# A change to a kernel

A Trainium2 kernel in raw Bass. Each change is traced through the code before it is run; then its result is given, and at the end why.

## The inputs

From the reference program:

~~~python
kernel_name = 'mk_decoder_preln_d2_seqx_r8_f68a12'
~~~

The reference program's inputs, by name, type and shape:

~~~text
x: float32 [32, 64, 256]
ctx_512: float32 [32, 64, 64]
L0_attn_W_Q: float32 [16, 256, 128]
L0_attn_W_K: float32 [16, 256, 128]
L0_attn_W_V: float32 [16, 256, 128]
L0_attn_W_O: float32 [16, 128, 256]
L0_attn_b_Q: float32 [16, 128]
L0_attn_b_K: float32 [16, 128]
L0_attn_b_V: float32 [16, 128]
L0_attn_b_O: float32 [256]
L0_ffn_ln1_w: float32 [256]
L0_ffn_ln2_w: float32 [256]
L0_ffn_Wq: float32 [256, 256]
L0_ffn_Wk: float32 [256, 256]
L0_ffn_Wv: float32 [256, 256]
L0_ffn_Wo: float32 [256, 256]
L0_ffn_A: float32 [256, 16]
L0_ffn_B: float32 [16, 1024]
L0_ffn_W_in_base: float32 [1024, 256]
L0_ffn_W_up_base: float32 [1024, 256]
L0_ffn_W_down: float32 [256, 1024]
L1_attn_W_mem: float32 [256, 288]
L1_attn_conv_k: float32 [4, 1, 288]
L1_attn_W_q: float32 [256, 512]
L1_attn_theta: float32 [1, 1, 32, 8, 8]
L1_attn_decay_slopes: float32 [28]
L1_attn_anchor_slopes: float32 [4]
L1_attn_score_scale: float32 [32]
L1_attn_W_re: float32 [32, 8, 48]
L1_attn_W_im: float32 [32, 8, 48]
L1_attn_norm_scale: float32 [1, 1, 32, 8]
L1_attn_W_out: float32 [768, 256]
L1_xattn_q_norm_w: float32 [256]
L1_xattn_k_norm_w: float32 [64]
L1_xattn_w_out: float32 [256, 256]
L1_ffn_gate_W_packed: int32 [2048, 128]
L1_ffn_gate_scales: float32 [2048, 8]
L1_ffn_up_W_packed: int32 [2048, 128]
L1_ffn_up_scales: float32 [2048, 8]
L1_ffn_down_W_packed: int32 [256, 1024]
L1_ffn_down_scales: float32 [256, 64]
~~~

## The kernel

This version passes the check below. Parts that the changes do not touch are left out, as marked.

~~~python
from contextlib import ExitStack
# ... lines 2 to 8 stand in the diff
F32R = mybir.dt.float32r
I32 = mybir.dt.int32
AX_X = mybir.AxisListType.X
P = 128
B, S, D = 32, 64, 256
TOK = B * S
NT = TOK // P
NC = D // P
EPS_LN = 1e-5
BIG = 3.0e38
def constant_columns():
# ... lines 20 to 23 left out
    at, out = 0, {}
# ... lines 25 to 28 left out
def constants():
    cols, width = constant_columns()
    c = np.zeros((P, width), np.float32)
    def put(name, a):
        at, n = cols[name]
# ... lines 34 to 37 left out
    seen = np.arange(S)[None, :] <= (p % S)[:, None]
# ... lines 39 to 59 left out
def run_steps(eng, n, parts, unroll=2, head=None):
    last = max(lag for _, lag in parts)
    if head is None:
        head = unroll * (1 + -(-(last + 2) // unroll))
    turns = (n - head) // unroll
    if turns < 2:
        head, turns = n + last, 0
    def step(s):
        for part, lag in parts:
# ... lines 69 to 74 left out
    with eng.Fori(0, turns) as r:
        for j in range(unroll):
            for part, lag in parts:
                at = head + j - lag
# ... lines 79 to 87 left out
class Core:
    def __init__(self, nc, ctx, ins):
        self.nc, self.ins, self.ctx = nc, ins, ctx
        self.cols, width = constant_columns()
        self.x = ctx.enter_context(nc.sbuf_tensor("x_rows", [P, NT, D], F32))
        self.const = ctx.enter_context(nc.sbuf_tensor("const", [P, width], F32))
        self.stats = ctx.enter_context(nc.sbuf_tensor("x_stats", [P, NT, 6], F32))
        self.stats_ready = False
        self.early_keys = nc.dram_tensor("early_keys", (P, NT * D), F32, kind="Internal").ap()
        self.early_tables = nc.dram_tensor("early_tables", (P, 2 * D), F32, kind="Internal").ap()
        self.early_values = nc.dram_tensor("early_values", (P, NT * 2 * 4 * 2 * 17), F32, kind="Internal").ap()
        self.stored_weights = nc.dram_tensor("stored_weights", (PIECES, P, 6 * D), F32, kind="Internal").ap()
    def c(self, name, rows=P):
        at, n = self.cols[name]
        return self.const[0:rows, at:at + n]
class Room:
    used = []
    kept = None
    def __init__(self, nc, ctx, tag):
        self.nc, self.ctx, self.tag = nc, ctx, tag
    def sb(self, name, shape, dt=F32):
        return self.ctx.enter_context(self.nc.sbuf_tensor(f"{self.tag}_{name}", shape, dt))
    def ps(self, name, shape):
        return self.ctx.enter_context(self.nc.psum_tensor(f"{self.tag}_{name}", shape, F32))
    def sems(self, *names):
        made = [Room.kept.enter_context(self.nc.semaphore(f"{self.tag}_{n}")) for n in names]
        Room.used += made
        return made
# ... lines 116 to 118 left out
        Room.kept, Room.used = ctx, []
# ... lines 120 to 129 left out
def token_stats(core, mv, rstd, tag, rms_eps=None, factor=None, prefetch=None, beside=None):
    nc = core.nc
    with ExitStack() as ctx:
        room = Room(nc, ctx, tag)
        stats, ready = core.stats, core.stats_ready
        core.stats_ready = False
# ... lines 136 to 180 left out
def split_tokens(core, parts, mv, factor, tag, column_step=1, beside=None):
    nc = core.nc
    with ExitStack() as ctx:
        room = Room(nc, ctx, tag)
        xn = room.sb("xn", [P, 4, D])
        turned = room.ps("turned", [P, 4, 512])
        xn_done, turned_done, high_done, low_done = room.sems("xn_done", "turned_done", "high_done", "low_done")
# ... lines 188 to 224 left out
def stage_L0_attention(core):
    nc, ins = core.nc, core.ins
    H, E = 16, 128
    G = 4
    TG = NT // G
    U = H * G
    SCALE = float(1.0 / np.sqrt(np.float32(E)))
    with ExitStack() as octx:
        oroom = Room(nc, octx, "s1")
        xnT = oroom.sb("xnT", [P, 2, NC, NT, P], F32R)
        mv = oroom.sb("mv", [P, NT, 2])
        rstd = oroom.sb("rstd", [P, NT])
# ... lines 237 to 244 left out
        w_in, bias_in = (w_in0, w_in1), (bias_in0, bias_in1)
# ... lines 246 to 271 left out
        with ExitStack() as ctx:
# ... lines 273 to 283 left out
            zT = room.sb("zT", [P, 2, TG * P], F32R)
# ... lines 285 to 313 left out
            def _(pe):
                def weights(slot, part, m, c):
                    return w_parts[:, slot, part, m, c * E:(c + 1) * E]
# ... lines 317 to 346 left out
                def scores(u, rnd, k):
# ... lines 348 to 350 left out
                    for t in range(TG):
                        for b in range(2):
                            at = t * P + b * S
# ... lines 354 to 381 left out
            def _(act):
# ... lines 383 to 397 left out
                def exponent(u, rnd, k):
                    act.wait_ge(shifted, u + 1)
                    nc.scalar.activation(ex[:, :, :], sc[:, :, :], ACT.Exp, scale=SCALE).then_inc(exped, 1)
                def probT_copy(u, rnd, k):
                    act.wait_ge(pT_full, u + 1)
                    nc.scalar.activation(probT[:, :], pT_ps[:, :], ACT.Copy).then_inc(pT_out, 1)
# ... lines 404 to 408 left out
                    def part(u, rnd, k):
                        if k >= G:
                            return
                        act.wait_ge(v_full, u + k + half + 1)
                        nc.scalar.activation(v[:, k, 2 * half:2 * half + 2, :, :],
                                             v_ps[:, :].rearrange("p (t h e) -> p t h e", t=2, h=2), ACT.Copy) \
                            .then_inc(v_out, 1)
# ... lines 416 to 436 left out
            def _(dve):
                nc.vector.memset(prob[:, :, :], 0.0).then_inc(zeroed, 1)
                dve.wait_ge(zeroed, 1)
# ... lines 440 to 442 left out
                last.then_inc(zeroed, 1)
                dve.wait_ge(zeroed, 2)
                def z_low_part(u, rnd, k):
                    dve.wait_ge(z_high, u + 1)
                    nc.vector.scalar_tensor_tensor(out=zT[:, 1, :], in0=z_ps[:, :], scalar=bias[:, k // G, 2:3],
                                                   in1=zT[:, 0, :], op0=ALU.add, op1=ALU.subtract).then_inc(z_low, 1)
                def shift(u, rnd, k):
# ... lines 450 to 456 left out
                    nc.vector.tensor_tensor(sc[:, :, :], sc[:, :, :], mx[:, :].unsqueeze(2).to_broadcast([P, TG, S]),
                                            ALU.subtract).then_inc(shifted, 1)
                def add_out(u, rnd, k):
# ... lines 460 to 464 left out
                    if isinstance(u, int) and u >= U - G:
                        dve.wait_ge(o_out, u + 1)
                        for t in range(t0, t0 + TG):
                            nc.vector.bn_stats(core.stats[:, t, :], core.x[:, t, :])
                def normalise(u, rnd, k):
                    dve.wait_ge(exped, u + 1)
                    nc.vector.tensor_reduce(sm[:, :], ex[:, :, :], AX_X, ALU.add).then_inc(summed, 1)
# ... lines 472 to 474 left out
                    for b in range(2):
                        rows = slice(b * S, (b + 1) * S)
                        last = nc.vector.tensor_tensor(prob[rows, :, b * S:(b + 1) * S], ex[rows, :, :],
                                                       rs[rows, :].unsqueeze(2).to_broadcast([S, TG, S]), ALU.mult)
                    last.then_inc(prob_done, 1)
# ... lines 480 to 486 stand in the diff
    PAIRS = HEADS // 2
    U = 2 * NT
    CHUNK = 4
    SCALE = float(1.0 / np.sqrt(8.0))
    with ExitStack() as octx:
        oroom = Room(nc, octx, "s2")
        mv = oroom.sb("mv", [P, NT, 2])
        rstd = oroom.sb("rstd", [P, NT])
# ... lines 495 to 497 left out
        loads = oroom.sems("in0", "in1", "in2", "in3")
        (zeroed,) = oroom.sems("zeroed")
        def load_context(sp, first=0, last=1):
            for n in range(first, last):
                tiles = slice(n * CHUNK, (n + 1) * CHUNK)
                sp.dma_start(krep[:, tiles, :, :, :].rearrange("p t r b s -> p t (r b s)"),
                             ins["ctx_rep4"][tiles, :, :].rearrange("t p n -> p t n")).then_inc(loads[n], 16)
                sp.dma_start(vrow[:, tiles, :, :].rearrange("p t b d -> p (t b d)"),
                             ins["ctx_values"][:, 2 * n * CHUNK * S:2 * (n + 1) * CHUNK * S]).then_inc(loads[n], 16)
        def ones_column(pool):
            nc.gpsimd.tensor_copy(vbd[:, :, :, :, :, E].rearrange("p k b v h -> p (k b v) h"),
                                  core.c("half2").unsqueeze(1).to_broadcast([P, 4 * KV, 2])).then_inc(zeroed, 1)
        token_stats(core, mv, rstd, "s2n", prefetch=load_context, beside=ones_column)
        with ExitStack() as ctx:
# ... lines 512 to 525 left out
            (xn_done, x_full, x_out, kbd_done, vbd_done, s_full, maxed, shifted, exped, pT_full, pT_out, o_full,
             inverted, att_done, added) = room.sems(
                "xn_done", "x_full", "x_out", "kbd_done", "vbd_done", "s_full", "maxed", "shifted", "exped",
                "pT_full", "pT_out", "o_full", "inverted", "att_done", "added")
            block = ctx.enter_context(nc.Block())
            def scores_of():
                return s_ps[:, :, 0:GQ * S].rearrange("p m (g s) -> p m g s", s=S)
            def attended_of():
                return o_ps[:, 0:HEADS * (E + 1)].rearrange("p (h e) -> p h e", e=E + 1)
# ... lines 535 to 540 stand in the diff
                def operands(u, rnd, n):
                    i, r, k = u // 2, u % 2, u // 2 % 2
                    if r:
                        return
                    wait(pool, x_full, i - 1)
                    nc.gpsimd.tensor_scalar(xn[:, k, :], core.x[:, i, :], mv[:, i, 0:1], rstd[:, i:i + 1],
                                            ALU.subtract, ALU.mult).then_inc(xn_done, 1)
                    pool.wait_ge(loads[i // CHUNK], 32)
# ... lines 549 to 555 left out
                def values(u, rnd, n):
# ... lines 557 to 566 left out
                def add(u, rnd, n):
                    i, r = u // 2, u % 2
                    cols = slice(r * P, (r + 1) * P)
# ... lines 570 to 576 stand in the diff
                    dve.wait_ge(s_full, u + 1)
                    nc.vector.tensor_reduce(mx[:, :].rearrange("p (m g) -> p m g", m=4), scores_of(), AX_X, ALU.max) \
                        .then_inc(maxed, 1)
                    dve.wait_ge(maxed, u + 1)
                    wait(dve, exped, u)
                    nc.vector.tensor_tensor(
                        sc[:, :, :].rearrange("p (m g) s -> p m g s", m=4), scores_of(),
                        mx[:, :].rearrange("p (m g) -> p m g", m=4).unsqueeze(3).to_broadcast([P, 4, GQ, S]),
                        ALU.subtract).then_inc(shifted, 1)
                def attended(u, rnd, n):
                    dve.wait_ge(o_full, u + 1)
                    nc.vector.reciprocal(rs[:, :].unsqueeze(2), attended_of()[:, :, E:E + 1]).then_inc(inverted, 1)
                    dve.wait_ge(inverted, u + 1)
                    wait(dve, added, u - 1)
                    nc.vector.tensor_tensor(att[:, u % 2, :].rearrange("p (h e) -> p h e", e=E),
# ... lines 592 to 598 stand in the diff
                    act.wait_ge(shifted, u + 1)
                    wait(act, pT_full, 2 * (u - 1))
                    nc.scalar.activation(ex[:, u % 2, :, :], sc[:, :, :], ACT.Exp, scale=SCALE).then_inc(exped, 1)
                def probT_copy(half):
                    def part(u, rnd, n):
                        act.wait_ge(pT_full, 2 * u + half + 1)
                        wait(act, o_full, u - 1)
                        nc.scalar.activation(probT[:, u % 2, 4 * half:4 * half + 4, :],
                                             pT_ps[:, half, :].rearrange("p (n q) -> p n q", q=P), ACT.Copy) \
                            .then_inc(pT_out, 1)
                    return part
                def xT_copy(u, rnd, n):
                    i, r, k = u // 2, u % 2, u // 2 % 2
                    if r:
                        return
                    act.wait_ge(x_full, i + 1)
# ... lines 615 to 621 stand in the diff
                pe.wait_ge(zeroed, 1)
                def keep_busy(first, later):
                    def part(u, rnd, n):
                        if not isinstance(u, int) or u > 1:
                            return
                        for _ in range(later if u else first):
                            nc.tensor.matmul(o_ps[:, :], core.c("ident"), core.c("age"), start=True, stop=True)
# ... lines 629 to 639 left out
                def scores(u, rnd, n):
# ... lines 641 to 644 left out
                    for b in range(2):
                        for m in range(4):
                            rows = slice(32 * m, 32 * m + 32)
# ... lines 648 to 653 left out
                    def part(u, rnd, n):
                        pe.wait_ge(exped, u + 1)
                        wait(pe, pT_out, 2 * u - 1 + half)
                        for m in range(4):
                            pair = half * 4 + m
                            last = nc.tensor.transpose(pT_ps[:, half, m * P:(m + 1) * P],
                                                       ex[:, u % 2, 2 * pair:2 * pair + 2, :]
                                                       .rearrange("p h s -> p (h s)"), core.c("ident"))
                        last.then_inc(pT_full, 1)
# ... lines 663 to 683 left out
def attention16(core, mode, tag, mv, rstd, factor, w, zT=None, mT=None, beside=None, prefetch=None):
    nc, ins = core.nc, core.ins
    own = mode == "ffn"
    H, E, R = 16, 16, 16
    PAIRS = H // 2
    EO = E + 1
    AT_ONCE = 2 if own else 1
    with ExitStack() as ctx:
        room = Room(nc, ctx, tag)
# ... lines 693 to 739 left out
        def _(dve):
# ... lines 741 to 745 left out
                nc.vector.scalar_tensor_tensor(out=w["shift"][:, :], in0=mv[:, :, 0], scalar=-1.0, in1=factor[:, :],
                                               op0=ALU.mult, op1=ALU.mult).then_inc(masks, 1)
            def attended(i, rnd, k):
# ... lines 749 to 756 left out
            def shift(i, rnd, k):
# ... lines 758 to 767 left out
            def spread_values(i, rnd, k):
                dve.wait_ge(v_full, i + 1)
                wait(dve, o_full, i - 2)
                for half in range(2):
                    rows = slice(half * S, (half + 1) * S)
# ... lines 773 to 776 left out
            def finish(i, rnd, k):
# ... lines 778 to 781 left out
                else:
                    dve.wait_ge(f_full, i + 1)
                    nc.vector.tensor_tensor(core.x[:, i, :], core.x[:, i, :], f_rows, ALU.add).then_inc(f_out, 1)
            def gather_stats(i, rnd, k):
                dve.wait_ge(f_out, i + 1)
                nc.vector.bn_stats(core.stats[:, i, :], core.x[:, i, :])
# ... lines 788 to 790 left out
        def _(pool):
            if own:
                nc.gpsimd.memset(vbd[:, :, :, :, :, :], 0.0).then_inc(zeroed, 1)
                pool.wait_ge(zeroed, 1)
                nc.gpsimd.tensor_copy(vbd[:, :, :, :, :, E].rearrange("p k b n h -> p (k b n) h"),
                                      core.c("half2").unsqueeze(1).to_broadcast([P, 6 * PAIRS, 2])) \
                    .then_inc(zeroed, 1)
            def residual(i, rnd, k):
                nc.gpsimd.tensor_scalar(yt[:, i % 2, :], core.x[:, i, :], mv[:, i, 0:1], rstd[:, i:i + 1],
                                        ALU.subtract, ALU.mult).then_inc(y_done, 1)
# ... lines 801 to 803 left out
            def rope(i, rnd, k):
# ... lines 805 to 815 left out
                nc.gpsimd.tensor_tensor(q_rows[:, i % 2, :], q_rows[:, i % 2, :], turned[:, i % 2, :], ALU.add) \
                    .then_inc(roped, 1)
            if not own:
# ... lines 819 to 825 stand in the diff
                wait(act, roped, i - 1)
                nc.scalar.activation(yt[:, i % 2, :], core.x[:, i, :], ACT.Identity, bias=w["shift"][:, i:i + 1],
                                     scale=factor[:, i:i + 1]).then_inc(normed, 1)
            def q_copy(n, k):
                nc.scalar.activation(qT[:, k, :, :], qk_ps[:, 0:NC * AT_ONCE * P].rearrange("p (c q) -> p c q", c=NC),
                                     ACT.Copy).then_inc(q_out, 1)
            def k_copy(n, k, at):
                rows = qk_ps[:, at:at + NC * AT_ONCE * P].rearrange("p (g s) -> p g s", s=S)
                for h in range(2):
                    last = nc.scalar.activation(kbd[:, k, :, :, h, :].rearrange("p c b s -> p (c b) s"), rows,
                                                ACT.Identity, scale=core.c("blk16")[:, h:h + 1])
                last.then_inc(k_out, 1)
            def operands(i, rnd, k):
# ... lines 839 to 849 left out
            def exponent(i, rnd, k):
                act.wait_ge(shifted, i + 1)
                wait(act, pT_full, 2 * (i - 1))
                nc.scalar.activation(ex[:, i % 2, :, :], sc[:, :, :], ACT.Exp, scale=0.25).then_inc(exped, 1)
            def probT_copy(half):
                def part(i, rnd, k):
                    act.wait_ge(pT_full, 2 * i + half + 1)
                    wait(act, o_full, i)
                    nc.scalar.activation(probT[:, half, :, :], pT_ps[:, :].rearrange("p (b q) -> p b q", q=P),
                                         ACT.Copy).then_inc(pT_out, 1)
                return part
            def attT_copy(i, rnd, k):
                act.wait_ge(aT_full, i + 1)
                wait(act, f_full, i)
                nc.scalar.activation(attT[:, :, :], aT_ps.rearrange("p (c q) -> p c q", c=NC), ACT.Copy) \
                    .then_inc(aT_out, 1)
            def tanh(i, rnd, k):
# ... lines 867 to 880 stand in the diff
        @block.tensor
        def _(pe):
            pe.wait_ge(masks, 2)
            if not own:
                pe.wait_ge(w["loaded"], 64)
# ... lines 886 to 901 left out
            def project_values(i, rnd, k):
                wait(pe, vbd_done, i)
                wait(pe, aT_out, i - 3)
                wv = w["wv"].rearrange("p c (n h e) -> p c h n e", h=2, e=E)
# ... lines 906 to 925 left out
            def scores(i, rnd, k):
# ... lines 927 to 933 left out
                for c in range(NC):
                    for b in range(2):
                        for j in range(4):
                            rows = slice(32 * j, 32 * j + 32)
                            at = n * P + b * S
# ... lines 939 to 944 left out
                def part(i, rnd, k):
                    pe.wait_ge(exped, i + 1)
                    wait(pe, pT_out, 2 * i + half)
                    for m in range(PAIRS // 2):
                        n = half * PAIRS // 2 + m
                        last = nc.tensor.transpose(pT_ps[:, m * P:(m + 1) * P],
                                                   ex[:, i % 2, 2 * n:2 * n + 2, :].rearrange("p h s -> p (h s)"),
                                                   core.c("ident"))
                    last.then_inc(pT_full, 1)
# ... lines 954 to 994 left out
                        last = nc.tensor.matmul(f_rows, attT[:, c, :], w["wo"][:, c, :],
                                                start=(c == 0), stop=(c == NC - 1))
# ... lines 997 to 1003 left out
def feed_forward(core, tag, zT, gate_w, up_w, down_w, F, kind, mod=None, ready=None, stats=False, early=None):
    nc = core.nc
    FC = F // P
    G = 4
    TG = NT // G
    U = G * FC
    with ExitStack() as ctx:
        room = Room(nc, ctx, tag)
# ... lines 1012 to 1017 left out
        g_full, u_full, acted, hid_done, high_done, low_done, used, o_out = room.sems(
            "g_full", "u_full", "acted", "hid_done", "high_done", "low_done", "used", "o_out")
# ... lines 1020 to 1026 left out
            def part(u, rnd, f):
                if not isinstance(u, int) or u % 2 or u >= 2 * G:
                    return
                g = u // 2
                mT, m_rows, _ = mod
                R, tiles = mT.shape[0], slice(g * TG, (g + 1) * TG)
                if engine_is_scalar:
                    for at in (0, 64):
                        nc.scalar.activation(m_rows[at:at + R, tiles, :], mT[:, tiles, :], ACT.Copy).then_inc(m_high, 1)
                else:
                    eng.wait_ge(m_high, 2 * (g + 1))
                    nc.vector.tensor_tensor(m_rows[32:32 + R, tiles, :], mT[:, tiles, :], m_rows[0:R, tiles, :],
                                            ALU.subtract).then_inc(m_low, 1)
# ... lines 1040 to 1117 left out
class EarlyKeys:
    H, KV, E = 16, 4, 16
    W = KV * E
    def __init__(self, core, room, w):
        nc = core.nc
        self.nc, self.core, self.ins = nc, core, core.ins
        W, E, KV = self.W, self.E, self.KV
        def floats(name):
            return w[name][:, :, :].rearrange("p c n -> p (c n)")
        def rows(flat):
            return flat.rearrange("p (t d) -> p t d", d=W)
        n = NT * W
        self.raw, self.rot = rows(floats("in")[:, 0:n]), rows(floats("in")[:, n:2 * n])
# ... lines 1131 to 1136 left out
        at = D + W + 2 * D
        self.ss, self.root, self.inv = (rest[:, at + j * NT:at + (j + 1) * NT] for j in range(3))
        self.values = floats("down")[:, 0:2 * n].rearrange("p (t b d) -> p t b d", b=2, d=W)
        self.vbd = room.sb("vbd", [P, NT, 2, KV, 2, E + 1])
        self.loaded, self.step_done, self.rooted, self.v_done, self.stored = room.sems(
            "loaded", "step_done", "rooted", "v_done", "stored")
    def sync(self, sp):
        ins, core = self.ins, self.core
# ... lines 1145 to 1157 left out
    def vector(self, u, rnd, f):
        if not isinstance(u, int):
            return
        nc, core, dve = self.nc, self.core, self.nc.vector
        H, KV, E, W = self.H, self.KV, self.E, self.W
# ... lines 1163 to 1185 left out
        elif u in (8, 9):
# ... lines 1187 to 1196 left out
        elif u == 11:
            dve.wait_ge(done, 8)
            nc.vector.tensor_tensor(self.kn, self.kn, self.rot, ALU.add).then_inc(done, 1)
        elif u in (12, 13):
# ... lines 1201 to 1204 left out
        elif u in (15, 16, 17, 18):
# ... lines 1206 to 1215 left out
    def scalar(self, u, rnd, f):
        if not isinstance(u, int) or u != 4:
            return
        self.nc.scalar.wait_ge(self.step_done, 2)
        self.nc.scalar.activation(self.root, self.ss, ACT.Sqrt, bias=self.core.c("eps_rms5"), scale=1.0 / self.W) \
            .then_inc(self.rooted, 1)
    def gpsimd(self, u, rnd, f):
        if not isinstance(u, int) or u not in (4, 8):
            return
        nc, core, pool = self.nc, self.core, self.nc.gpsimd
        KV, E = self.KV, self.E
        if u == 4:
            pool.wait_ge(self.loaded, 64)
            nc.gpsimd.tensor_tensor(
                self.vbd[:, :, :, :, :, 0:E].rearrange("p t b v h e -> p (t b v) h e"),
                self.values.rearrange("p t b (v e) -> p (t b v) e", e=E).unsqueeze(2)
                .to_broadcast([P, NT * 2 * KV, 2, E]),
                core.c("half2").unsqueeze(1).unsqueeze(3).to_broadcast([P, NT * 2 * KV, 2, E]), ALU.mult) \
                .then_inc(self.v_done, 1)
        else:
# ... lines 1236 to 1242 stand in the diff
        room = Room(nc, ctx, "s3")
        mv = room.sb("mv", [P, NT, 2])
        rstd = room.sb("rstd", [P, NT])
        factor = room.sb("factor", [P, NT])
        zT = room.sb("zT", [P, 2, NC, NT, P], F32R)
        mT = room.sb("mT", [R, NT, P])
        w = {"wv": room.sb("wv", [P, NC, D])}
# ... lines 1250 to 1265 stand in the diff
                w[n] = sroom.sb(n, [P, NC, D])
            w["A"] = sroom.sb("A", [P, NC, R])
            a2 = sroom.sb("a2", [P, NC, P])
# ... lines 1269 to 1289 stand in the diff
                for ci in range(NC):
                    for co in range(NC):
                        last = nc.tensor.matmul(wa_ps[:, ci, 0:R], w["wo"][:, co, ci * P:(ci + 1) * P],
                                                w["A"][:, co, :], start=(co == 0), stop=(co == NC - 1))
                last.then_inc(wa_full, 1)
                pe.wait_ge(a2_low, 1)
                for g in range(4):
                    for c in range(NC):
                        for pw, pz in PARTS:
                            last = nc.tensor.matmul(m_ps[:, g, :], a2_parts[:, pw, c, :],
                                                    zT[:, pz, c, g * 4:(g + 1) * 4, :].rearrange("p t q -> p (t q)"),
# ... lines 1301 to 1304 left out
            def _(pool):
                nc.gpsimd.memset(a2[:, :, :], 0.0).then_inc(a2_zeroed, 1)
            @block.scalar
            def _(act):
                act.wait_ge(w_in, ALL)
                for n, dst in (("wq", "q_parts"), ("wk", "k_parts")):
                    for c in range(NC):
                        nc.scalar.activation(w[dst][:, 0, c, :], w[n][:, c, :], ACT.Identity,
                                             scale=ln[:, 0, c:c + 1]).then_inc(q_high, 1)
                act.wait_ge(a2_done, NC)
                nc.scalar.activation(a2_parts[:, 0, :, :], a2[:, :, :], ACT.Copy).then_inc(a2_high, 1)
                for g in range(4):
                    act.wait_ge(m_full, g + 1)
                    nc.scalar.activation(mT[:, g * 4:(g + 1) * 4, :].rearrange("r t q -> r (t q)"), m_ps[0:R, g, :],
                                         ACT.Copy)
            @block.vector
            def _(dve):
                dve.wait_ge(w_in, ALL)
                dve.wait_ge(a2_zeroed, 1)
# ... lines 1324 to 1376 stand in the diff
    MEM = K * H
    TAPS = 4
    QW = KQ * H * M * 2
    GROUPS, TG = 4, NT // 4
# ... lines 1381 to 1384 left out
    UNITS = 2 * NT
    ROUND = 12582912.0
    TWO_PI = 6.2831845
    with ExitStack() as octx:
        oroom = Room(nc, octx, "s4")
        mv = oroom.sb("mv", [P, NT, 2])
        rstd = oroom.sb("rstd", [P, NT])
# ... lines 1392 to 1399 left out
        norm = oroom.sb("norm", [P, 2])
        w_bd = oroom.sb("w_bd", [P, 2, 2, 8, Y])
        w_out = oroom.sb("w_out", [P, 6, D])
        w2_in, w_ready = oroom.sems("w2_in", "w_ready")
        LOADS2 = 16 * 5
        with ExitStack() as ctx:
# ... lines 1406 to 1413 left out
            w_in, part_done = room.sems("w_in", "part_done")
            LOADS = 16 * 5
            x_in, ab, e, u1, lnu, t, ri, prod, mx0, slope, neg, scl = (small[:, n:n + 1] for n in range(12))
            def load_weights(sp):
                sp.dma_start(w_mem[:, :, :], ins["L1_attn_W_mem"].rearrange("(c p) n -> p c n", p=P)) \
                    .then_inc(w_in, 16)
                sp.dma_start(w_q[:, :, :], ins["L1_attn_W_q"].rearrange("(c p) n -> p c n", p=P)).then_inc(w_in, 16)
# ... lines 1421 to 1627 left out
                    def part(u, i, half):
                        dve.wait_ge(rounded, 2 * u + n_ + 1)
                        wait(dve, abs_done, u - 1)
                        nc.vector.scalar_tensor_tensor(
                            out=frac[:, half, n_ * 512:(n_ + 1) * 512], in0=whole[:, n_ * 512:(n_ + 1) * 512],
                            scalar=ROUND, in1=turns_ps[:, :], op0=ALU.subtract, op1=ALU.subtract) \
                            .then_inc(frac_done, 1)
                        if isinstance(u, int) and u == 1 and n_ == 1:
                            nc.vector.reciprocal(inv_den[:, :, :], den[:, :, :]).then_inc(inverted, 1)
                    return part
                def products(n_):
                    def part(u, i, half):
                        wait(dve, red_done, u - 1)
                        dve.wait_ge(c_full, 2 * u + n_ + 1)
                        src = c_ps[:, n_, :].rearrange("p (g k c) -> p g k c", g=2, k=8)
                        for part, dst, at in ((0, with_re, n_), (1, with_im, 1 - n_)):
                            last = nc.vector.tensor_tensor(
                                dst[:, half, at, :].rearrange("p (g k c) -> p g k c", g=2, k=8), src,
                                q_view(i, half, part), ALU.mult)
                        last.then_inc(prod_done, 1)
# ... lines 1648 to 1698 left out
                    def part(u, i, half):
                        act.wait_ge(turned, 2 * u + n_ + 1)
                        nc.scalar.activation(whole[:, n_ * 512:(n_ + 1) * 512], turns_ps[:, :], ACT.Identity,
                                             bias=core.c("round")).then_inc(rounded, 1)
# ... lines 1703 to 1734 left out
                    def part(u, i, half):
                        wait(pe, frac_done, 2 * u + n_)
                        nc.tensor.matmul(turns_ps[:, :], zc[:, half, bass.ds(i * P, P)],
                                         theta_bd[:, half, n_ * 64:(n_ + 1) * 64, :].rearrange("p c m -> p (c m)"),
                                         start=True, stop=True).then_inc(turned, 1)
                    return part
                def running_sums(n_):
                    def part(u, i, half):
                        pe.wait_ge(pcs_done, u + 1)
                        wait(pe, prod_done, 2 * u - 1 + n_)
                        for b in range(N // 512):
                            last = nc.tensor.matmul(c_ps[:, n_, b * 512:(b + 1) * 512], core.c("tri"),
                                                    pcs[:, half, n_, b * 512:(b + 1) * 512], start=True, stop=True)
                        last.then_inc(c_full, 1)
# ... lines 1749 to 1787 left out
def stage_L1_cross(core, prefetch):
    nc, ins = core.nc, core.ins
    KV, E = 4, 16
    W = KV * E
    with ExitStack() as ctx:
        room = Room(nc, ctx, "s5")
        mv = room.sb("mv", [P, NT, 2])
        rstd = room.sb("rstd", [P, NT])
        factor = room.sb("factor", [P, NT])
        keys = room.sb("keys", [P, NT, D])
        tables = room.sb("tables", [P, 2, D])
        shift = room.sb("shift", [P, NT])
        wo = room.sb("wo", [P, NC, D])
        vbd = room.sb("vbd", [P, NT, 2, KV, 2, E + 1])
        (loaded,) = room.sems("loaded")
# ... lines 1803 to 1812 left out
        core.stats_ready = True
PIECES = 16
class Dequantiser:
    def __init__(self, core, room):
        self.nc, self.ins, self.core = core.nc, core.ins, core
        self.packed = room.sb("packed", [P, 3, D], I32)
        self.scale = room.sb("scale", [P, 3, D])
        self.code = room.sb("code", [P, 3, D], I32)
        self.sign = room.sb("sign", [P, 3, D], I32)
        self.signed = room.sb("signed", [P, 3, D])
        self.over = room.sb("over", [P, 3, D])
        self.over6 = room.sb("over6", [P, 3, D])
        self.sized = room.sb("sized", [P, 3, D])
        self.full = room.sb("full", [P, 2, 3, D])
        self.halves = room.sb("halves", [P, 2, 2, 3, D], F32R)
        (self.arrived, self.decoded, self.scaled, self.overs, self.summed, self.sized_done, self.full_done,
         self.high_done, self.low_done, *self.stored) = room.sems(
            "arrived", "decoded", "scaled", "overs", "summed", "sized_done", "full_done", "high_done", "low_done",
            "stored0", "stored1")
    def load(self, sp, rnd):
        wait(sp, self.scaled, 2 * rnd)
        for dst, name in ((self.packed, "codes"), (self.scale, "scale_rows")):
            sp.dma_start(dst[:, :, :].unsqueeze(1), self.ins[name].rearrange("k p a n -> p k a n")[:, bass.ds(rnd, 1), :, :]) \
                .then_inc(self.arrived, 16)
# ... lines 1837 to 1868 left out
    def scalar(self, u, rnd, k):
# ... lines 1870 to 1872 left out
        if phase == 0:
# ... lines 1874 to 1877 left out
            nc.scalar.activation(self.over6[:, :, :], self.code[:, :, :], ACT.Relu, bias=self.core.c("minus_12"),
                                 scale=2.0).then_inc(self.overs, 1)
# ... lines 1880 to 1894 left out
class StoredWeights:
    def __init__(self, core, room):
        self.core = core
        self.parts = room.sb("parts", [P, 2, 3, 2, 2048], F32R)
        self.arrived = room.sems(*(f"arrived{k}" for k in range(PIECES // 2)))
    def load(self, sp):
        for j in range(PIECES):
            for half in range(2):
                sp.dma_start(self.filled(half, j).bitcast(F32),
                             self.core.stored_weights[j, :, half * 3 * D:(half + 1) * 3 * D]
                             .rearrange("p (a n) -> p a n", a=3)).then_inc(self.arrived[j // 2], 16)
    def gate(self, part, c, f):
        return self.parts[:, part, 0, c, f * P:(f + 1) * P]
    def up(self, part, c, f):
        return self.parts[:, part, 1, c, f * P:(f + 1) * P]
    def down(self, part, f):
# ... lines 1911 to 1920 left out
def stage_L1_ffn(core, w):
    nc, ins = core.nc, core.ins
    F = 2048
    with ExitStack() as ctx:
        room = Room(nc, ctx, "s6")
        mv = room.sb("mv", [P, NT, 2])
        rstd = room.sb("rstd", [P, NT])
        zT = room.sb("zT", [P, 2, NC, NT, P], F32R)
# ... lines 1929 to 1968 left out
        core = Core(nc, ctx, ins)
# ... lines 1970 to 1974 left out
def load(core):
    with ExitStack() as ctx:
        (x_in,) = Room(core.nc, ctx, "ld").sems("x_in")
        block = ctx.enter_context(core.nc.Block())
        @block.sync
        def _(sp):
            sp.dma_start(core.x[:, :, :], core.ins["x"].rearrange("(t p) d -> p t d", p=P)).then_inc(x_in, 16)
            sp.dma_start(core.const[:, :], core.ins["const"]).then_inc(x_in, 16)
            sp.wait_ge(x_in, 32)
def store(core, out):
    with ExitStack() as ctx:
        (stored,) = Room(core.nc, ctx, "st").sems("stored")
        block = ctx.enter_context(core.nc.Block())
        @block.sync
# ... lines 1989 to 1995 stand in the diff
    from concourse.bass_utils import run_bass_kernel_spmd
    arrays = {}
    for name, a in inputs.items():
# ... lines 1999 to 2006 left out
    ins, given = {}, {}
    for name, a in arrays.items():
        if name in USED:
            ins[name] = nc.dram_tensor(f"in_{name}", a.shape, mybir.dt.from_np(a.dtype), kind="ExternalInput").ap()
# ... lines 2011 to 2015 left out
~~~

## The check

Each version is built for the chip and then run in the instruction-level simulator with its race detector on. The run must end, and the outputs must be finite and agree with the reference within bounds. A version can fail by a data race, a semaphore race, a deadlock, NaN or inf, wrong values, a read of memory that it has not written, or a refusal by the build. The simulator fills memory that was never written with NaN and refuses most reads of bytes that still belong to an earlier tile.

## Change 1, to the kernel above

~~~diff
--- before.py
+++ after.py
@@ -2,7 +2,7 @@
 import numpy as np
 import concourse.bass as bass
 from concourse import mybir
-STAGES = "12345"
+STAGES = "1245"
 ALU = mybir.AluOpType
 ACT = mybir.ActivationFunctionType
 F32 = mybir.dt.float32
@@ -480,7 +480,62 @@
                 run_steps(dve, U, [(shift, 3), (normalise, 3), (z_low_part, 4), (add_out, 5), (deq.vector, 3)],
                           unroll=8)
                 core.stats_ready = True
-def stage_L0_cross(core):
+class FfnWeights:
+    F, R = 1024, 16
+    CHUNK = 512
+    def __init__(self, core, room):
+        self.nc, self.core, self.ins = core.nc, core, core.ins
+        F, R = self.F, self.R
+        self.room = room
+        self.parts = {n: room.sb(n + "_parts", [P, 2, 2 * F], F32R) for n in ("in", "up", "down")}
+        self.B = room.sb("B", [64 + R, F])
+        self.b_high = room.sb("b_high", [64 + R, F], F32R)
+        self.b_rows = room.sb("b_rows", [64 + R, F], F32R)
+        self.all = room.sb("all", [P, 3, NC * F])
+        self.ln = room.sb("ln", [P, 2, NC])
+        self.loaded, self.scaled, self.high_done, self.low_done, self.zeroed = room.sems(
+            "loaded", "scaled", "high_done", "low_done", "zeroed")
+    def raw(self, name):
+        n = ("in", "up", "down").index(name)
+        return self.all[:, n, :].rearrange("p (c n) -> p c n", c=2 * self.F // (D if name == "down" else self.F))
+    def load(self, sp):
+        ins = self.ins
+        for name, src in (("in", "WinT"), ("up", "WupT"), ("down", "WdownT")):
+            sp.dma_start(self.raw(name), ins[src].rearrange("(c p) n -> p c n", p=P)).then_inc(self.loaded, 16)
+        for at in (0, 32, 64):
+            sp.dma_start(self.B[at:at + self.R, :], ins["L0_ffn_B"]).then_inc(self.loaded, 16)
+        sp.dma_start(self.ln[:, :, :], ins["ln_ffn"].rearrange("a (c p) -> p a c", p=P),
+                     allow_slow_non_contiguous=True).then_inc(self.loaded, 16)
+    def scalar(self, u, rnd, n):
+        nc, act = self.nc, self.nc.scalar
+        F, R = self.F, self.R
+        step = u - 8
+        if step in (0, 1, 2, 3):
+            act.wait_ge(self.loaded, 112)
+            rows = self.all[:, step // 2, (step % 2) * F:(step % 2 + 1) * F]
+            nc.scalar.activation(rows, rows, ACT.Identity, scale=self.ln[:, 1, step % 2:step % 2 + 1]) \
+                .then_inc(self.scaled, 1)
+        elif step in (4, 5, 6, 7, 8, 9):
+            name, at = ("in", "up", "down")[(step - 4) // 2], step % 2 * F
+            act.wait_ge(self.scaled, 4)
+            nc.scalar.activation(self.parts[name][:, 0, at:at + F], self.all[:, (step - 4) // 2, at:at + F], ACT.Copy) \
+                .then_inc(self.high_done, 1)
+        elif step in (10, 11, 12):
+            act.wait_ge(self.zeroed, 1)
+            at, dst = ((0, self.b_rows), (32, self.b_rows), (64, self.b_high))[step - 10]
+            nc.scalar.activation(dst[at:at + R, :], self.B[at:at + R, :], ACT.Copy).then_inc(self.high_done, 1)
+    def gpsimd(self, u, rnd, n):
+        nc, pool = self.nc, self.nc.gpsimd
+        R, C = self.R, self.CHUNK
+        if u == 0:
+            nc.gpsimd.memset(self.b_rows[:].bitcast(F32), 0.0).then_inc(self.zeroed, 1)
+        step = u - 14
+        if step in range(12):
+            name, at = ("in", "up", "down")[step // 4], step % 4 * C
+            pool.wait_ge(self.high_done, step // 2 + 1)
+            nc.gpsimd.tensor_tensor(self.parts[name][:, 1, at:at + C], self.all[:, step // 4, at:at + C],
+                                    self.parts[name][:, 0, at:at + C], ALU.subtract).then_inc(self.low_done, 1)
+def stage_L0_cross(core, beside):
     nc, ins = core.nc, core.ins
     E, KV, GQ = 8, 8, 4
     HEADS = 16
@@ -535,6 +590,7 @@
             @block.sync
             def _(sp):
                 load_context(sp, 1, NT // CHUNK)
+                beside.load(sp)
             @block.gpsimd
             def _(pool):
                 pool.wait_ge(zeroed, 1)
@@ -570,7 +626,7 @@
                     pool.wait_ge(att_done, u + 1)
                     nc.gpsimd.tensor_tensor(core.x[:, i, cols], core.x[:, i, cols], att[:, u % 2, :], ALU.add) \
                         .then_inc(added, 1)
-                run_steps(pool, U, [(add, 5), (operands, 0), (values, 3)], unroll=2, head=U + 5)
+                run_steps(pool, U, [(add, 5), (operands, 0), (values, 3), (beside.gpsimd, 0)], unroll=2, head=U + 5)
             @block.vector
             def _(dve):
                 def shift(u, rnd, n):
@@ -592,7 +648,12 @@
                                             attended_of()[:, :, 0:E],
                                             rs[:, :].unsqueeze(2).to_broadcast([P, HEADS, E]), ALU.mult) \
                         .then_inc(att_done, 1)
-                run_steps(dve, U, [(shift, 3), (attended, 5)], unroll=2, head=U + 5)
+                def gather_stats(u, rnd, n):
+                    if u % 2:
+                        dve.wait_ge(added, u + 1)
+                        nc.vector.bn_stats(core.stats[:, u // 2, :], core.x[:, u // 2, :])
+                run_steps(dve, U, [(shift, 3), (attended, 5), (gather_stats, 7)], unroll=2, head=U + 7)
+                core.stats_ready = True
             @block.scalar
             def _(act):
                 def exponent(u, rnd, n):
@@ -615,7 +676,8 @@
                     wait(act, s_full, 2 * (i - 1))
                     nc.scalar.activation(xT[:, k, :, :], x_ps[:, 0:D].rearrange("p (r q) -> p r q", r=2), ACT.Copy) \
                         .then_inc(x_out, 1)
-                run_steps(act, U, [(exponent, 4), (probT_copy(1), 5), (xT_copy, 2), (probT_copy(0), 4)], unroll=2,
+                run_steps(act, U, [(exponent, 4), (probT_copy(1), 5), (xT_copy, 2), (probT_copy(0), 4),
+                                (beside.scalar, 0)], unroll=2,
                           head=U + 5)
             @block.tensor
             def _(pe):
@@ -819,7 +881,7 @@
                 pool.wait_ge(w["loaded"], 64)
             steps(pool, [(residual if own else rope, 0)])
             if beside:
-                beside[1](pool)
+                beside(pool)
         @block.scalar
         def _(act):
             def normalise(i, rnd, k):
@@ -867,14 +929,11 @@
                 act.wait_ge(f_full, i + 1)
                 wait(act, f_out, i)
                 nc.scalar.activation(th[:, :], f_ps, ACT.Tanh).then_inc(tanhed, 1)
-            def weights(i, rnd, k):
-                if i % 2 == 1 and i // 2 < len(beside[0]):
-                    beside[0][i // 2](act)
             if not own:
                 act.wait_ge(masks, 3)
             if own:
                 steps(act, [(probT_copy(0), 3), (tanh, 5), (operands, 0), (probT_copy(1), 3), (attT_copy, 4),
-                            (exponent, 2), (weights, 0)])
+                            (exponent, 2)])
             else:
                 steps(act, [(normalise, 0), (probT_copy(0), 3), (operands, 1), (probT_copy(1), 3), (attT_copy, 4),
                             (exponent, 2)])
@@ -1236,7 +1295,7 @@
             nc.gpsimd.tensor_copy(self.vbd[:, :, :, :, :, E].rearrange("p t b v h -> p (t b v) h"),
                                   core.c("half2").unsqueeze(1).to_broadcast([P, NT * 2 * KV, 2])) \
                 .then_inc(self.v_done, 1)
-def stage_L0_ffn(core):
+def stage_L0_ffn(core, early):
     nc, ins = core.nc, core.ins
     F, R = 1024, 16
     with ExitStack() as ctx:
@@ -1250,16 +1309,12 @@
         for n in ("q_parts", "k_parts"):
             w[n] = room.sb(n, [P, 2, NC, D], F32R)
         w["WoA"] = room.sb("WoA", [P, NC, R])
-        parts = {n: room.sb(n + "_parts", [P, 2, 2 * F], F32R) for n in ("in", "up", "down")}
-        w["B"] = room.sb("B", [64 + R, F])
-        b_high = room.sb("b_high", [64 + R, F], F32R)
-        b_rows = room.sb("b_rows", [64 + R, F], F32R)
+        parts, ln = early.parts, early.ln
+        w["all"] = early.all
+        for name in ("in", "up", "down"):
+            w[name] = early.raw(name)
         m_rows = room.sb("m_rows", [64 + R, NT, P], F32R)
-        w["all"] = room.sb("all", [P, 3, NC * F])
-        for n, (name, c) in enumerate((("in", NC), ("up", NC), ("down", F // P))):
-            w[name] = w["all"][:, n, :].rearrange("p (c n) -> p c n", c=c)
-        high_done, low_done, zeroed = room.sems("high_done", "low_done", "zeroed")
-        ln = room.sb("ln", [P, 2, NC])
+        (zeroed,) = room.sems("zeroed")
         with ExitStack() as sctx:
             sroom = Room(nc, sctx, "s3w")
             for n in ("wq", "wk", "wo"):
@@ -1269,21 +1324,16 @@
             a2_parts = sroom.sb("a2_parts", [P, 2, NC, P], F32R)
             w_in, wa_full, a2_zeroed, a2_done, a2_high, a2_low, q_high, m_full = sroom.sems(
                 "w_in", "wa_full", "a2_zeroed", "a2_done", "a2_high", "a2_low", "q_high", "m_full")
-            loads = (("wq", "WqT"), ("wk", "WkT"), ("wv", "WvT"), ("wo", "L0_ffn_Wo"), ("A", "L0_ffn_A"),
-                     ("in", "WinT"), ("up", "WupT"), ("down", "WdownT"))
+            loads = (("wq", "WqT"), ("wk", "WkT"), ("wv", "WvT"), ("wo", "L0_ffn_Wo"), ("A", "L0_ffn_A"))
             def load_weights(sp):
                 for dst, src in loads:
                     sp.dma_start(w[dst][:, :, :], ins[src].rearrange("(c p) n -> p c n", p=P)).then_inc(w_in, 16)
-                for at in (0, 32, 64):
-                    sp.dma_start(w["B"][at:at + R, :], ins["L0_ffn_B"]).then_inc(w_in, 16)
-                sp.dma_start(ln[:, :, :], ins["ln_ffn"].rearrange("a (c p) -> p a c", p=P),
-                             allow_slow_non_contiguous=True).then_inc(w_in, 16)
             token_stats(core, mv, rstd, "s3n", "eps_rms", factor, prefetch=load_weights)
             split_tokens(core, zT, mv, factor, "s3t")
             wa_ps = sroom.ps("wa_ps", [P, NC, 512])
             m_ps = sroom.ps("m_ps", [P, 4, 512])
             block = sctx.enter_context(nc.Block())
-            ALL = 16 * (len(loads) + 4)
+            ALL = 16 * len(loads)
             @block.tensor
             def _(pe):
                 pe.wait_ge(w_in, ALL)
@@ -1324,53 +1374,35 @@
                 for c in range(NC):
                     nc.vector.tensor_scalar(a2[:, c, 0:R], w["A"][:, c, :], ln[:, 1, c:c + 1], None, ALU.mult) \
                         .then_inc(a2_done, 1)
-                for names, norm in ((("wv",), 0), (("in", "up"), 1)):
-                    for n in names:
-                        for c in range(NC):
-                            nc.vector.tensor_scalar(w[n][:, c, :], w[n][:, c, :], ln[:, norm, c:c + 1], None, ALU.mult)
-                    if norm == 0:
-                        dve.wait_ge(a2_high, 1)
-                        nc.vector.tensor_tensor(a2_parts[:, 1, :, :], a2[:, :, :], a2_parts[:, 0, :, :], ALU.subtract) \
-                            .then_inc(a2_low, 1)
+                for c in range(NC):
+                    nc.vector.tensor_scalar(w["wv"][:, c, :], w["wv"][:, c, :], ln[:, 0, c:c + 1], None, ALU.mult)
+                dve.wait_ge(a2_high, 1)
+                nc.vector.tensor_tensor(a2_parts[:, 1, :, :], a2[:, :, :], a2_parts[:, 0, :, :], ALU.subtract) \
+                    .then_inc(a2_low, 1)
                 for n, (raw, dst) in enumerate((("wq", "q_parts"), ("wk", "k_parts"))):
                     for c in range(NC):
                         dve.wait_ge(q_high, 2 * n + c + 1)
                         nc.vector.scalar_tensor_tensor(out=w[dst][:, 1, c, :], in0=w[raw][:, c, :],
                                                        scalar=ln[:, 0, c:c + 1], in1=w[dst][:, 0, c, :],
                                                        op0=ALU.mult, op1=ALU.subtract)
+                nc.vector.tensor_tensor(early.b_rows[64:64 + R, :], early.B[64:64 + R, :], early.b_high[64:64 + R, :],
+                                        ALU.subtract)
                 dve.wait_ge(wa_full, 1)
                 nc.vector.tensor_copy(w["WoA"][:, :, :], wa_ps[:, :, 0:R])
-        def high_part(name):
-            def part(act):
-                nc.scalar.activation(parts[name][:, 0, :], flat(name), ACT.Copy).then_inc(high_done, 1)
-            return part
-        def high_rows(act):
-            act.wait_ge(zeroed, 2)
-            for at, dst in ((0, b_rows), (32, b_rows), (64, b_high)):
-                last = nc.scalar.activation(dst[at:at + R, :], w["B"][at:at + R, :], ACT.Copy)
-            last.then_inc(high_done, 1)
-        def low_parts(pool):
-            for rows in (b_rows, m_rows):
-                nc.gpsimd.memset(rows[:].bitcast(F32), 0.0).then_inc(zeroed, 1)
-            for n, name in enumerate(parts):
-                pool.wait_ge(high_done, n + 1)
-                nc.gpsimd.tensor_tensor(parts[name][:, 1, :], flat(name), parts[name][:, 0, :], ALU.subtract) \
-                    .then_inc(low_done, 1)
-            pool.wait_ge(high_done, len(parts) + 1)
-            pool.wait_ge(low_done, len(parts))
-            pool.wait_ge(zeroed, 2)
-            nc.gpsimd.tensor_tensor(b_rows[64:64 + R, :], w["B"][64:64 + R, :], b_high[64:64 + R, :], ALU.subtract) \
-                .then_inc(low_done, 1)
-            pool.wait_ge(low_done, len(parts) + 1)
-        def flat(name):
-            return w[name][:, :, :].rearrange("p c n -> p (c n)")
+        def zero_rows(pool):
+            nc.gpsimd.memset(m_rows[:].bitcast(F32), 0.0).then_inc(zeroed, 1)
         def part_of(name):
             return lambda part, c, f: parts[name][:, part, c * F + f * P:c * F + (f + 1) * P]
-        attention16(core, "ffn", "s3a", mv, rstd, factor, w, zT, mT, beside=([high_part(n) for n in parts] + [high_rows], low_parts))
+        attention16(core, "ffn", "s3a", mv, rstd, factor, w, zT, mT, beside=zero_rows)
         feed_forward(core, "s3f", zT, part_of("in"), part_of("up"),
-                     lambda part, f: parts["down"][:, part, f * D:(f + 1) * D], F, ACT.Silu, (mT, m_rows, b_rows),
+                     lambda part, f: parts["down"][:, part, f * D:(f + 1) * D], F, ACT.Silu, (mT, m_rows, early.b_rows),
                      stats=True, early=EarlyKeys(core, room, w))
         core.stats_ready = True
+def stage_L0_cross_and_ffn(core):
+    with ExitStack() as ctx:
+        early = FfnWeights(core, Room(core.nc, ctx, "s3e"))
+        stage_L0_cross(core, early)
+        stage_L0_ffn(core, early)
 def stage_L1_attention(core):
     nc, ins = core.nc, core.ins
     K, KQ, M, H = 32, 4, 8, 8
@@ -1989,7 +2021,7 @@
         def _(sp):
             sp.dma_start(out.rearrange("(t p) d -> p t d", p=P), core.x[:, :, :]).then_inc(stored, 16)
             sp.wait_ge(stored, 16)
-STAGE = {"1": stage_L0_attention, "2": stage_L0_cross, "3": stage_L0_ffn, "4": stage_L1_attention,
+STAGE = {"1": stage_L0_attention, "2": stage_L0_cross_and_ffn, "4": stage_L1_attention,
          "5": stage_L1_cross_and_ffn}
 def kernel(**inputs):
     import concourse.bacc as bacc
~~~

### Trace

1. Diff in order.
   - STAGES drops "3", and STAGE["2"] becomes a combined function.
   - FfnWeights is new: `all`, three `parts`, `B`, `b_high`, `b_rows`, `ln` and five semaphores.
   - The cross stage's sync block adds `beside.load(sp)`.
   - Its Pool steps add `beside.gpsimd` at lag 0.
   - Its Vector steps add `gather_stats` at lag 7 and set `stats_ready`.
   - Its Scalar steps add `beside.scalar` at lag 0.
   - attention16 calls `beside(pool)` and loses the `weights` part.
   - The ffn stage takes its buffers from `early`, loads five tensors instead of nine plus, drops the in/up scaling, moves the b_rows low part to Vector, and keeps only the m_rows memset on Pool.

2. Do the step functions see integers? In the cross stage U = 2*16 = 32. Pool and Scalar have head 37 and Vector has 39, so `turns = (n - head) // unroll` is -3 and -4. Both are below 2, so `head, turns = n + last, 0`: everything is unrolled, and `u - 8`, `u % 2` and slice indices are plain integers. Scalar work occupies u = 8..20 and Pool work u = 0 and 14..25, inside 0..31.

3. The loads. Three weights, three copies of B and one ln make seven DMAs, 7*16 = 112, equal to `act.wait_ge(self.loaded, 112)`. This is the full total, so the Trainium skill's warning in DMA: Bandwidth & Descriptors, that partial counts do not show which bytes landed, is met. `raw("in")` has c = 2048//1024 = 2, and `raw("down")` has c = 2048//256 = 8, matching the removed construction `("down", F // P)` with 1024/128 = 8. The pieces of B fill rows 0..15, 32..47 and 64..79; only those rows are read.

4. The Scalar chain. u=8: step 0 scales all[:,0,0:1024] by ln[:,1,0]. u=9 takes c=1, and u=10 and 11 take "up". The old code scaled in and up by `ln[:, norm, c:c + 1]` with norm 1, so the values agree. u=12..17 wait for scaled 4 and write high halves: step 4 is in at 0, step 5 in at 1024, step 9 down at 1024. Down is unscaled, as before. Could u=12 read a scaled row before its in-place write lands? All four increments come from those writes, so scaled 4 means all have completed. u=18..20 wait for zeroed 1 and copy B into b_rows at 0 and 32 and into b_high at 64. The memset at Pool u=0 is the only increment of zeroed.

5. The Pool chain. Pool step k at u=14+k waits for high_done k//2+1. k=0: columns 0..511 of in, high_done 1, the half 0..1023. k=5: name up, columns 512..1023, high_done 3, up's first half. k=11: down, columns 1536..2047, high_done 6, down's second half. Each wait covers the half it reads, and raw `all` is already settled because the high copy followed the scaling and the loads. All operands are SBUF, legal for GpSimd. The memset's b_rows rows 64..79 are rewritten only in a later block.

6. Do the new waits form a cycle? Pool turn 14+k needs Scalar turn 12+k//2, always at least two turns earlier. Scalar's exponent at turn s needs Vector's shift of turn s-1. Vector's gather at turn s, with u=s-7, needs `added` u+1, which Pool's add makes at turn u+5 = s-2. k=0: Pool stops at 14 on Scalar 12, which needs Vector 11; Vector's gather u=3, at its turn 10, needs added 4 from Pool turn 8, passed. k=11: Pool 25 needs Scalar 17, Vector 16, gather u=9, Pool add at turn 14. Tail: gather u=31 at Vector turn 38 needs added 32, made at Pool turn 36. Every new edge points to an earlier turn. PE's order stands partly in left-out lines, but PE gains no instruction or wait.

7. Is `gather_stats` ordered with core.x? At odd u it waits for added u+1, so both column halves (r=0 from u-1, r=1 from u) of tile u//2 have landed. u=1 waits for 2 and reads tile 0; u=31 waits for 32 and reads tile 15. The Pool adds are the only printed writers of core.x in this block. core.stats was consumed by token_stats in the preceding block, which also set `stats_ready = False`; the new True then serves the s3n call. The ready path with rms_eps lies in left-out lines 136 to 180.

8. The ffn prologue. Five loads give ALL = 80, matching `16 * len(loads)`. ln is no longer under w_in; ACT waited for it in the cross block, and the block boundary carries it. B and b_high likewise arrive in the earlier block, so Vector's subtract into rows 64..79 has settled inputs, all starting at partition 64. Does the boundary cover an untracked tail? The existing WoA copy and `mT` activation end their block without an increment and are read in attention16, so passing operation depends on it. a2_low, a2_done and q_high keep their counts: the subtract still waits for a2_high 1.

9. Removed waits. low_parts ended with waits on low_done and zeroed. Parts now finish a whole stage earlier, and m_rows is zeroed in the attention block and first written in feed_forward, in a later block. b_rows is complete after the prologue: zero fill, rows 0 and 32 from Scalar, row 64 from Vector. `parts["down"]` and `part_of` read the same layout. EarlyKeys overwrites raw in and down only in feed_forward, after the low parts have read them. w["B"] no longer exists; no printed line reads it.

10. Space. `early` adds 24576 + 49152 + 3*4096 + 16 = 86032 bytes per partition during the cross stage. The ffn stage held these same buffers before, so its peak hardly moves. The cross stage's allocations are partly left out, so its total cannot be formed; printed shapes such as ex, probT and krep are of the order of 8 to 16 KiB each, which leaves ample room under about 208 KiB. Semaphores: three net additions, but merged stages may hold both sets at once; the printed names suggest that both fit.

11. The riskiest new access is Vector's read of core.x in gather_stats, closed by `dve.wait_ge(added, u + 1)`. The next is the unwaited read of B and b_high in the prologue, closed by the block boundary after Scalar's full load wait. No fault was found in the printed lines. Residual doubt lies in the space of the cross stage and in unseen users of `beside` or w["B"]. The forecast is a pass.

Verdict before the run: it passes the check (chance of passing: 87 in 100).

### Result

The version passed the check. It also gave the right result on a Trainium2 chip.

## Why change 1 passed

A near version failed with a data race:

~~~text
RaceCondition: Serialization hazard (Pool instruction with Q7 core 4 reading SBUF partitions 64-79 then Pool instruction with Q7 core 0 reading SBUF partitions 64-79): the earlier instruction is Pool instruction #138 and engine Pool is only synchronized with Pool instructions through #129 when the current instruction issues; two Q7 cores both reading, or both writing, the same 16 SBUF partitions at the same time can corrupt data and hang the Pool engine (seen on trn2 hardware). Make the Pool engine wait for the earlier instruction's completion before it issues the current one.
Earlier instruction:
[cut]
~~~

From that version to this one:

~~~diff
--- before.py
+++ after.py
@@ -536,8 +536,4 @@
             nc.gpsimd.tensor_tensor(self.parts[name][:, 1, at:at + C], self.all[:, step // 4, at:at + C],
                                     self.parts[name][:, 0, at:at + C], ALU.subtract).then_inc(self.low_done, 1)
-        elif step == 12:
-            pool.wait_ge(self.high_done, 9)
-            nc.gpsimd.tensor_tensor(self.b_rows[64:64 + R, :], self.B[64:64 + R, :], self.b_high[64:64 + R, :],
-                                    ALU.subtract).then_inc(self.low_done, 1)
 def stage_L0_cross(core, beside):
     nc, ins = core.nc, core.ins
@@ -1390,4 +1386,6 @@
                                                        scalar=ln[:, 0, c:c + 1], in1=w[dst][:, 0, c, :],
                                                        op0=ALU.mult, op1=ALU.subtract)
+                nc.vector.tensor_tensor(early.b_rows[64:64 + R, :], early.B[64:64 + R, :], early.b_high[64:64 + R, :],
+                                        ALU.subtract)
                 dve.wait_ge(wa_full, 1)
                 nc.vector.tensor_copy(w["WoA"][:, :, :], wa_ps[:, :, 0:R])
~~~

The easiest place to break is the low half of `b_rows`, the one added subtraction that starts at partition 64. The near version issued it on Pool as `step == 12`, with `self.b_rows[64:64 + R, :]` as output and matching inputs. Its only wait was `pool.wait_ge(self.high_done, 9)`, which counts Scalar increments and did not cover Pool instruction #138.

Cores are counted from an operand's start partition. A tile starting at 0 gives 64-79 to core 4, while an operand starting at 64 gives them to core 0. The current instruction is that subtract: the repair takes only it off Pool, and its start at 64 gives 64-79 to core 0, as the message says of the later instruction. The printed part of the message does not name the code line of instruction #138, whose operand gives 64-79 to core 4; Pool was synchronized only through #129.

This version runs the subtract in the ffn prologue as `nc.vector.tensor_tensor(early.b_rows[64:64 + R, :], ...`, so this Pool pair is gone. The remaining `beside.gpsimd` operands start at partition 0 and keep the same core map.

The old `low_parts` also subtracted on Pool at 64. There `pool.wait_ge(low_done, len(parts))` and `pool.wait_ge(zeroed, 2)` stood before it, and `pool.wait_ge(low_done, len(parts) + 1)` after it.

The trace in hindsight. Step 5 comes nearest, closing the Pool chain's data waits and leaving `b_rows` row 64 to a later block. It checks only "legal for GpSimd", however, and no step compares start partitions on Pool, so the real risk went unnamed.

Step 1 is false in "five tensors instead of nine plus": the old tuple had eight entries, with four more DMAs, twelve in all. Step 9 is false in "ended with waits on low_done and zeroed": the `zeroed` wait stood before the last subtract, and only a `low_done` wait followed it. Step 10 is false in "printed shapes such as ex, probT and krep": their declarations are left out.

Step 10's space and semaphore totals rested on unprinted lines; the result settles them for this version.

To carry over. When a subtract on a partition slice joins other Pool work, compare its start partition with those of earlier Pool instructions reading the same partitions. If the starts give those partitions to different Q7 cores, look for a Pool wait on the earlier instruction's completion, since a wait on Scalar's counter alone did not supply one here.
